# A change to a kernel

A Trainium2 kernel in raw Bass. Each change is traced through the code before it is run; then its result is given, and at the end why.

## The inputs

From the reference program:

~~~python
kernel_name = 'mk_lm_tower_d1_tok_ids256_r4_0626ef'
~~~

The reference program's inputs, by name, type and shape:

~~~text
x: int32 [8, 256]
L0_tok_emb: float32 [50257, 64]
L0_tok_W: float32 [64, 64, 9]
L0_tok_b: float32 [64]
L0_attn_W_ih_0: float32 [256, 64]
L0_attn_W_hh_0: float32 [256, 256]
L0_attn_b_ih_0: float32 [256]
L0_attn_b_hh_0: float32 [256]
L0_attn_W_ih_1: float32 [256, 256]
L0_attn_W_hh_1: float32 [256, 256]
L0_attn_b_ih_1: float32 [256]
L0_attn_b_hh_1: float32 [256]
L0_attn_fc_w: float32 [64, 256]
L0_attn_fc_b: float32 [64]
L0_ffn_router_w: float32 [8, 64]
L0_ffn_w1: float32 [8, 64, 64]
L0_ffn_b1: float32 [8, 64]
L0_ffn_w2: float32 [8, 64, 64]
L0_ffn_b2: float32 [8, 64]
~~~

## The kernel

This version passes the check below. Lines that stand in the diff are not repeated here, as marked.

~~~python
import concourse.bass as bass
from concourse import mybir
from contextlib import ExitStack
F32 = mybir.dt.float32
BF16 = mybir.dt.bfloat16
I32 = mybir.dt.int32
U32 = mybir.dt.uint32
ALU = mybir.AluOpType
ACT = mybir.ActivationFunctionType
AX = mybir.AxisListType
BATCH, TIME = 8, 256
VOCAB, D, TAPS = 50257, 64, 9
HID = 256
EXPERTS = 8
HALO = TAPS // 2
PAD = 2 * HALO
STEPS = 16
# ... lines 18 to 24 stand in the diff
FT = (WIN + 127) // 128
PAIRS = EXPERTS // 2
EPS = 1e-5
def hi(ap):
    return ap.bitcast(BF16)[..., 1::2]
def build(nc, ids, table, conv_w, conv_b, wih0, whh0, bih0, bhh0, wih1, whh1, bih1, bhh1,
          fc_w, fc_b, router, w1, b1, w2, b2, ident, sel, expert_no, out):
    out_v = out.rearrange("b t d -> t b d")
    with ExitStack() as ctx:
        def sb(name, shape, dt=F32):
            return ctx.enter_context(nc.sbuf_tensor(name, shape, dt))
        def bank(name):
            return ctx.enter_context(nc.psum_tensor(name, [128, 512], F32))
# ... lines 38 to 45 stand in the diff
        conv_sb = sb("conv_sb", [128, FT, D])
        fc_sb = sb("fc_sb", [128, KT, D])
        conv_bias = sb("conv_bias", [D, 1])
        fc_bias = sb("fc_bias", [D, 1])
        router_sb = sb("router_sb", [D, EXPERTS])
        w1_sb = sb("w1_sb", [D + 1, EXPERTS * D])
        w2_sb = sb("w2_sb", [128, PAIRS, D])
        b2_sb = sb("b2_sb", [EXPERTS, D])
        id_sb = sb("id_sb", [128, 128])
        sel_f = sb("sel_f", [PARTS * EXPERTS, PAIRS * 128])
        sel_sb = sb("sel_sb", [PARTS * EXPERTS, PAIRS * 128], BF16)
        eno_sb = sb("eno_sb", [128, EXPERTS])
        ones = sb("ones", [1, SUB * BATCH], BF16)
        half_neg = sb("half_neg", [128, 1])
        warm = sb("warm", [1, 1])
        ids_sb = sb("ids_sb", [TOK, TILES], I32)
        start_f = sb("start_f", [TOK, TILES])
        start_row = sb("start_row", [TOK, TILES], U32)
        row_now = sb("row_now", [TOK, 1], U32)
        window = sb("window", [TOK, WIN])
        winT = sb("winT", [128, FT, TOK])
        convT = sb("convT", [D, TOK])
        h_now = sb("h_now", [TOK, D])
        h_all = sb("h_all", [TOK, TILES * D])
# ... lines 70 to 76 stand in the diff
        h2 = sb("h2", [TOK, D])
        xn2 = sb("xn2", [TOK, D + 1])
        x2T = sb("x2T", [D + 1, TOK])
        hx = sb("hx", [TOK, D])
# ... lines 81 to 87 stand in the diff
        c1 = sb("c1", [TOK, EXPERTS])
        c2 = sb("c2", [TOK, EXPERTS])
        comb = sb("comb", [TOK, PARTS, EXPERTS])
        combT = sb("combT", [PARTS * EXPERTS, TOK])
        act = sb("act", [128, PAIRS, TOK])
        actc = sb("actc", [128, PAIRS, TOK])
        yT = sb("yT", [D, TOK])
        o_sb = sb("o_sb", [TOK, D])
        pre = [[bank(f"pre{l}{j}") for j in range(2)] for l in range(2)]
        bank_t, bank_a, bank_f, bank_u = bank("bank_t"), bank("bank_a"), bank("bank_f"), bank("bank_u")
        pre_v = [[p[:, 0:KT * SUB * 24].rearrange("p (m s c) -> p m s c", m=KT, s=SUB) for p in pl] for pl in pre]
        winT_ps = bank_t[:, :].rearrange("p (f t) -> p f t", t=TOK)
        cb_ps = winT_ps
        win4_ps, convT_ps = bank_a[0:64, 0:128], bank_a[0:D, 128:256]
        h_ps, xT_ps = bank_a[:, 256:256 + D], bank_a[0:D + 1, 320:448]
        fcT_ps, h2_ps, x2T_ps = bank_f[0:D, 0:128], bank_f[:, 128:128 + D], bank_f[0:D + 1, 192:320]
        logit_ps, combT_ps = bank_f[:, 320:328], bank_f[0:24, 336:464]
        u_ps = bank_u[:, :].rearrange("p (e t) -> p e t", t=TOK)
        yT_ps, y_ps = bank_u[0:D, 0:128], bank_u[:, 128:128 + D]
        ld_ids, ld_rnn0, ld_rnn1, ld_conv, ld_moe, ld_misc, ld_bias = (
            sem(n) for n in ("ld_ids", "ld_rnn0", "ld_rnn1", "ld_conv", "ld_moe", "ld_misc", "ld_bias"))
        init_done, split0, split1, split_own, moe_ready, starts_ready = (
            sem(n) for n in ("init_done", "split0", "split1", "split_own", "moe_ready", "starts_ready"))
        prod_done = [sem("prod_done0"), sem("prod_done1")]
        sum_done = [sem("sum_done0"), sem("sum_done1")]
        tanh_done = [sem("tanh_done0"), sem("tanh_done1")]
# ... lines 114 to 127 stand in the diff
        block = ctx.enter_context(nc.Block())
        FULL = dict(gather=True, l0=True, l1_old=True, l1_new=True, a=True, f1=True, f2=True)
        def only(**k):
            return {**dict.fromkeys(FULL, False), **k}
        FIRST = [(-1, only(a=True, gather=True)), (0, only(l0=True, l1_new=True, a=True, gather=True)),
                 (1, {**FULL, "f2": False}), (2, FULL)]
        LAST = [(TILES - 2, {**FULL, "gather": False}), (TILES - 1, {**FULL, "a": False, "gather": False}), (TILES, only(l1_old=True, f1=True, f2=True)),
                (TILES + 1, only(f2=True))]
        LOOP = (3, TILES - 2)
        def periods(eng, body):
            for i, has in FIRST:
                body(i, has)
            with eng.Fori(*LOOP) as i:
                body(i, FULL)
            for i, has in LAST:
                body(i, has)
        def reach(eng, semaphore, value):
            if isinstance(value, int) and value <= 0:
# ... lines 146 to 151 stand in the diff
        def l1_here(has, s):
            return has["l1_old"] if s < LAG else has["l1_new"]
        @block.sync
# ... lines 155 to 166 stand in the diff
            sp.dma_start(bias1[0:1, 0, :], bih1).then_inc(ld_rnn1, 16)
            sp.dma_start(b1_tmp[:], bhh1).then_inc(ld_rnn1, 16)
            sp.dma_start(w1_sb[0:D, :], w1).then_inc(ld_moe, 16)
            sp.dma_start(w1_sb[D:D + 1, :], b1).then_inc(ld_moe, 16)
            sp.dma_start(w2_sb[:], w2.rearrange("(g p) d -> p g d", p=128)).then_inc(ld_moe, 16)
            sp.dma_start(b2_sb[:], b2).then_inc(ld_moe, 16)
            sp.dma_start(router_sb[:], router).then_inc(ld_moe, 16)
            sp.dma_start(sel_f[:], sel).then_inc(ld_moe, 16)
            sp.dma_start(eno_sb[:], expert_no).then_inc(ld_moe, 16)
            def store(t):
                sp.wait_ge(o_done, t + 1)
                sp.dma_start(out_v[bass.ds(t * STEPS, STEPS), :, :], o_sb[:]).then_inc(stored, 16)
            with sp.Fori(0, TILES) as t:
                store(t)
            sp.wait_ge(stored, 16 * TILES)
        @block.gpsimd
        def _(pool):
            nc.gpsimd.memset(half_neg[:], -0.5).then_inc(init_done, 1)
            nc.gpsimd.memset(xn[:, D:D + 1], 1.0).then_inc(init_done, 1)
            nc.gpsimd.memset(xn2[:, D:D + 1], 1.0).then_inc(init_done, 1)
            pool.wait_ge(init_done, 6)
            pool.wait_ge(starts_ready, 1)
            def gather(t):
                reach(pool, win_t, t)
                reach(pool, gathered, 16 * t)
                nc.gpsimd.tensor_copy(row_now[:], start_row[:, bass.ds(t, 1)])
                pool.drain()
                pool.indirect_dma_start(out=window[:, :], out_offset=None, in_=table,
                                        in_offset=bass.IndirectOffsetOnAxis(ap=row_now[:, 0:1], axis=0)
# ... lines 196 to 203 stand in the diff
                    reach(pool, rw_done, t)
                    nc.gpsimd.tensor_tensor(gap[:, 0:1], top[:, 0:1], top[:, 1:2], ALU.subtract)
                    nc.gpsimd.tensor_tensor(gap[:, 1:2], top[:, 1:2], top[:, 0:1], ALU.subtract).then_inc(gap_done, 1)
                    waits_apart(pool, (topi_done, t + 1), (rw_done, t + 1))
                    nc.gpsimd.tensor_scalar(share[:], rw[:], 0.5, 0.5, ALU.mult, ALU.add).then_inc(share_done, 1)
                    waits_apart(pool, (share_done, t + 1))
                    nc.gpsimd.tensor_scalar(c1[:], eno_sb[:], top_f[:, 0:1], share[:, 0:1], ALU.is_equal, ALU.mult)
                    nc.gpsimd.tensor_scalar(c2[:], eno_sb[:], top_f[:, 1:2], share[:, 1:2], ALU.is_equal, ALU.mult).then_inc(c12, 1)
# ... lines 212 to 217 stand in the diff
                    nc.gpsimd.tensor_copy(h_all[:, bass.ds(t * D, D)], h_now[:]).then_inc(h_saved, 1)
                    waits_apart(pool, (st1, t + 1))
                    nc.gpsimd.tensor_scalar(ve1[:], mv1[:, 1:2], EPS, None, ALU.add).then_inc(var1, 1)
                    pool.wait_ge(var1, t + 1)
                    nc.gpsimd.tensor_tensor(rs1[:], ve1[:], half_neg[:], ALU.pow).then_inc(rs1_done, 1)
                    waits_apart(pool, (xT_t, t), (rs1_done, t + 1))
                    nc.gpsimd.tensor_scalar(xn[:, 0:D], h_now[:], mv1[:, 0:1], rs1[:], ALU.subtract, ALU.mult).then_inc(xn_done, 1)
                if has["f1"]:
                    t = i - 1
                    waits_apart(pool, (st2, t + 1))
                    nc.gpsimd.tensor_scalar(ve2[:], mv2[:, 1:2], EPS, None, ALU.add).then_inc(var2, 1)
                    pool.wait_ge(var2, t + 1)
                    nc.gpsimd.tensor_tensor(rs2[:], ve2[:], half_neg[:], ALU.pow).then_inc(rs2_done, 1)
                    waits_apart(pool, (x2T_t, t), (rs2_done, t + 1))
                    nc.gpsimd.tensor_scalar(xn2[:, 0:D], h2[:], mv2[:, 0:1], rs2[:], ALU.subtract, ALU.mult).then_inc(xn2_done, 1)
                    pool.wait_ge(xn2_done, t + 1)
                    reach(pool, o_done, t)
                    nc.gpsimd.tensor_tensor(hx[:], h2[:], xn2[:, 0:D], ALU.add).then_inc(hx_done, 1)
            periods(pool, body)
        @block.scalar
        def _(ac):
            ac.dma_start(conv_sb[:, 0:FT - 1, :], conv_w[0:(FT - 1) * 128, :].rearrange("(f p) d -> p f d", p=128)).then_inc(ld_conv, 16)
            ac.dma_start(conv_sb[0:WIN - (FT - 1) * 128, FT - 1, :], conv_w[(FT - 1) * 128:WIN, :]).then_inc(ld_conv, 16)
            ac.dma_start(fc_sb[:], fc_w.rearrange("(k p) d -> p k d", p=128)).then_inc(ld_conv, 16)
            ac.dma_start(conv_bias[:], conv_b).then_inc(ld_misc, 16)
            ac.dma_start(fc_bias[:], fc_b).then_inc(ld_misc, 16)
            ac.wait_ge(init_done, 6)
            nc.scalar.activation(warm[:], half_neg[0:1, :], ACT.Gelu)
            ac.wait_ge(ld_misc, 32)
            def tanh(l, i, s, slot):
                ac.wait_ge(sum_done[l], 16 * i + (s + 1 - LAG * l))
                nc.scalar.activation(hid[l][:, slot, :, 0, :], z[l][:], ACT.Tanh).then_inc(tanh_done[l], 1)
            def filler(i, has, s, b):
# ... lines 251 to 295 stand in the diff
                for s in range(STEPS):
                    if has["l0"]:
                        tanh(0, i, s, s)
                    filler(i, has, s, 0)
                    if l1_here(has, s):
                        tanh(1, i, s, (s - LAG) % STEPS)
                    filler(i, has, s, 1)
            periods(ac, body)
        @block.vector
        def _(dve):
            for l in range(2):
                nc.vector.memset(hid[l][:, STEPS - 1], 0.0).then_inc(init_done, 1)
            nc.vector.memset(ones[:], 1.0).then_inc(init_done, 1)
            dve.wait_ge(ld_ids, 16)
            nc.vector.tensor_scalar(start_f[:], ids_sb[:], float(-HALO), float(VOCAB - 1 + HALO), ALU.max, ALU.min).then_inc(split_own, 1)
            dve.wait_ge(split_own, 1)
            nc.vector.tensor_scalar(start_row[:], start_f[:], float(PAD - HALO), None, ALU.add).then_inc(starts_ready, 1)
            own = [1]
            def split(w, done):
                for p in (1, 2):
                    ins = nc.vector.tensor_tensor(w[:, p, :], w[:, p - 1, :], hi(w[:, p - 1, :]), ALU.subtract)
                    if p == 1:
                        own[0] += 1
                        ins.then_inc(split_own, 1)
# ... lines 320 to 329 stand in the diff
                dve.wait_ge(ld_rnn1, 64)
                nc.vector.tensor_tensor(bias1[:, 0, :], bias1[:, 0, :], b1_tmp[:], ALU.add).then_inc(split_own, 1)
# ... lines 332 to 338 stand in the diff
            def count(l, i, s):
                return 16 * i + (s + 1 - LAG * l)
            def add_groups(l, i, s, slot):
                dve.wait_ge(prod_done[l], count(l, i, s))
# ... lines 343 to 412 stand in the diff
                        nc.vector.tensor_tensor(o_sb[:], y_ps, hx[:], ALU.add).then_inc(o_done, 1)
            def body(i, has):
                for s in range(STEPS):
# ... lines 416 to 429 stand in the diff
        @block.tensor
        def _(pe):
            mm = nc.tensor.matmul
            pe.wait_ge(init_done, 6)
            pe.wait_ge(ld_conv, 64)
            def recurrent(l, i, s, slot):
                reach(pe, state_ready[l], 16 * i + (s - LAG * l))
                prev = (slot - 1) % STEPS
                for k in range(KT):
                    moving = hi(hid[l][:, prev, k].rearrange("p c b -> p (c b)"))
                    for m in range(KT):
                        for p in range(PARTS):
                            w = hi(whh_sb[l][:, p, k * HID + m * 128:k * HID + m * 128 + 128])
                            last = mm(pre_v[l][slot // SUB][:, m, slot % SUB, :], w, moving,
# ... lines 444 to 463 stand in the diff
                              hid[1][:, j * SUB:(j + 1) * SUB, k, 0, :],
# ... lines 465 to 559 stand in the diff
                for s in range(STEPS):
                    if has["l0"]:
                        recurrent(0, i, s, s)
                    filler(i, has, s, 0)
                    if l1_here(has, s):
                        recurrent(1, i, s, (s - LAG) % STEPS)
                    filler(i, has, s, 1)
            periods(pe, body)
_NAMES = ["ids", "table", "conv_w", "conv_b", "wih0", "whh0", "bih0", "bhh0", "wih1", "whh1", "bih1", "bhh1",
          "fc_w", "fc_b", "router", "w1", "b1", "w2", "b2", "ident", "sel", "expert_no"]
def kernel(**inputs):
    import numpy as np
    import concourse.bacc as bacc
    from concourse.bass_utils import run_bass_kernel_spmd
    v = {k: np.asarray(a) for k, a in inputs.items()}
    emb = v["L0_tok_emb"]
    selector = np.zeros((PARTS, EXPERTS, PAIRS, 2, D), np.float32)
    for e in range(EXPERTS):
        selector[:, e, e // 2, e % 2, :] = 1.0
    a = {
        "ids": v["x"].T.reshape(TILES, TOK).T,
        "table": np.concatenate([np.repeat(emb[:1], PAD, 0), emb, np.repeat(emb[-1:], PAD, 0)]),
        "conv_w": v["L0_tok_W"].transpose(2, 1, 0).reshape(WIN, D),
        "conv_b": v["L0_tok_b"].reshape(D, 1),
        "wih0": v["L0_attn_W_ih_0"].T, "whh0": v["L0_attn_W_hh_0"].T,
        "bih0": v["L0_attn_b_ih_0"].reshape(1, HID), "bhh0": v["L0_attn_b_hh_0"].reshape(1, HID),
        "wih1": v["L0_attn_W_ih_1"].T, "whh1": v["L0_attn_W_hh_1"].T,
        "bih1": v["L0_attn_b_ih_1"].reshape(1, HID), "bhh1": v["L0_attn_b_hh_1"].reshape(1, HID),
        "fc_w": v["L0_attn_fc_w"].T, "fc_b": v["L0_attn_fc_b"].reshape(D, 1),
        "router": v["L0_ffn_router_w"].T,
        "w1": v["L0_ffn_w1"].transpose(1, 0, 2).reshape(D, EXPERTS * D), "b1": v["L0_ffn_b1"].reshape(1, EXPERTS * D),
        "w2": v["L0_ffn_w2"].reshape(EXPERTS * D, D), "b2": v["L0_ffn_b2"],
        "ident": np.eye(128, dtype=np.float32),
        "sel": selector.reshape(PARTS * EXPERTS, PAIRS * 128),
        "expert_no": np.tile(np.arange(EXPERTS, dtype=np.float32), (TOK, 1)),
    }
    nc = bacc.Bacc("TRN2", target_bir_lowering=False, num_devices=1)
    arrays, args = {}, []
    for name in _NAMES:
        x = np.ascontiguousarray(a[name])
        arrays[f"in_{name}"] = x
        args.append(nc.dram_tensor(f"in_{name}", x.shape, mybir.dt.from_np(x.dtype), kind="ExternalInput").ap())
    out = nc.dram_tensor("out", (BATCH, TIME, D), F32, kind="ExternalOutput").ap()
    build(nc, *args, out)
    r = run_bass_kernel_spmd(nc, [arrays], core_ids=[0])
    return r.results[0]["out"]
~~~

## The check

Each version is built for the chip and then run in the instruction-level simulator with its race detector on. The run must end, and the outputs must be finite and agree with the reference within bounds. A version can fail by a data race, a semaphore race, a deadlock, NaN or inf, wrong values, a read of memory that it has not written, or a refusal by the build. The simulator fills memory that was never written with NaN and refuses most reads of bytes that still belong to an earlier tile.

## Change 1, to the kernel above

~~~diff
--- before.py
+++ after.py
@@ -18,7 +18,7 @@
 TOK = STEPS * BATCH
 TILES = TIME // STEPS
 SUB = 8
-LAG = SUB + 1
+LAG = SUB + 2
 PARTS = 3
 KT = HID // 128
 WIN = TAPS * D
@@ -38,8 +38,8 @@
         def sem(name):
             return ctx.enter_context(nc.semaphore(name))
         whh_sb = [sb(f"whh{l}", [128, PARTS, KT * HID]) for l in range(2)]
-        wih1_sb = sb("wih1_sb", [128, PARTS, KT * HID])
-        wih0_sb = sb("wih0_sb", [D + 1, PARTS, HID])
+        wih1_sb = sb("wih1_sb", [128, KT * HID])
+        wih0_sb = sb("wih0_sb", [D + 1, HID])
         bias1 = sb("bias1", [1, PARTS, HID])
         b_tmp = sb("b_tmp", [D + 1, HID])
         b1_tmp = sb("b1_tmp", [1, HID])
@@ -70,7 +70,7 @@
         stats1, mv1, ve1, rs1 = sb("stats1", [TOK, 6]), sb("mv1", [TOK, 2]), sb("ve1", [TOK, 1]), sb("rs1", [TOK, 1])
         stats2, mv2, ve2, rs2 = sb("stats2", [TOK, 6]), sb("mv2", [TOK, 2]), sb("ve2", [TOK, 1]), sb("rs2", [TOK, 1])
         xn = sb("xn", [TOK, D + 1])
-        xT = sb("xT", [D + 1, STEPS, PARTS, BATCH])
+        xT = sb("xT", [D + 1, STEPS * BATCH])
         hid = [sb(f"hid{l}", [128, STEPS, KT, PARTS, BATCH]) for l in range(2)]
         z = [sb(f"z{l}", [128, KT, BATCH]) for l in range(2)]
         fcT = sb("fcT", [D, TOK])
@@ -81,7 +81,6 @@
         top = sb("top", [TOK, 8])
         top_i = sb("top_i", [TOK, 8], U32)
         top_f = sb("top_f", [TOK, 2])
-        logit = sb("logit", [TOK, EXPERTS])
         gap = sb("gap", [TOK, 2])
         rw = sb("rw", [TOK, 2])
         share = sb("share", [TOK, 2])
@@ -114,14 +113,14 @@
         rest_done = [sem("rest_done0"), sem("rest_done1")]
         state_ready = [sem("state_ready0"), sem("state_ready1")]
         (gathered, win_t, win_sb, conv_done, conv_sb_done, h_t, h_sb, st1a, st1, var1, rs1_done, xn_done,
-         xT_t, xT_sb, xT_rest, xT_done) = (sem(n) for n in (
+         xT_t, xT_sb) = (sem(n) for n in (
              "gathered", "win_t", "win_sb", "conv_done", "conv_sb_done", "h_t", "h_sb", "st1a", "st1", "var1",
-             "rs1_done", "xn_done", "xT_t", "xT_sb", "xT_rest", "xT_done"))
+             "rs1_done", "xn_done", "xT_t", "xT_sb"))
         (fc_done, fc_sb_done, h2_t, h2_done, st2a, st2, var2, rs2_done, xn2_done, x2T_t, x2T_sb, logit_done, hx_done,
-         logit_sb, top_done, topi_done, gap_done, rw_done, c12, comb_hi, comb_rest, comb_done, combT_t, combT_sb,
+         top_done, topi_done, gap_done, rw_done, c12, comb_hi, comb_rest, comb_done, combT_t, combT_sb,
          u_done, cb_done, index_done, act_done, actc_done, y_done, yT_sb, y_t, o_done, stored) = (sem(n) for n in (
              "fc_done", "fc_sb_done", "h2_t", "h2_done", "st2a", "st2", "var2", "rs2_done", "xn2_done", "x2T_t", "x2T_sb",
-             "logit_done", "hx_done", "logit_sb", "top_done", "topi_done", "gap_done", "rw_done", "c12", "comb_hi",
+             "logit_done", "hx_done", "top_done", "topi_done", "gap_done", "rw_done", "c12", "comb_hi",
              "comb_rest", "comb_done", "combT_t", "combT_sb", "u_done", "cb_done", "index_done", "act_done", "actc_done",
              "y_done", "yT_sb", "y_t", "o_done", "stored"))
         h_saved, share_done = sem("h_saved"), sem("share_done")
@@ -146,6 +145,7 @@
                 return
             eng.wait_ge(semaphore, value)
         def waits_apart(eng, *waits):
+            waits = [(semaphore, v if isinstance(v, int) else eng.to_reg(v)) for semaphore, v in waits]
             eng.wait_ge(init_done, 6)
             for semaphore, value in waits:
                 reach(eng, semaphore, value)
@@ -155,12 +155,12 @@
         def _(sp):
             sp.dma_start(ids_sb[:], ids).then_inc(ld_ids, 16)
             sp.dma_start(id_sb[:], ident).then_inc(ld_conv, 16)
-            sp.dma_start(wih0_sb[0:D, 0, :], wih0).then_inc(ld_bias, 16)
-            sp.dma_start(wih0_sb[D:D + 1, 0, :], bih0).then_inc(ld_bias, 16)
+            sp.dma_start(wih0_sb[0:D, :], wih0).then_inc(ld_bias, 16)
+            sp.dma_start(wih0_sb[D:D + 1, :], bih0).then_inc(ld_bias, 16)
             sp.dma_start(b_tmp[D:D + 1, :], bhh0).then_inc(ld_bias, 16)
             sp.dma_start(whh_sb[0][:, 0, :].rearrange("p (k m) -> p k m", k=KT),
                          whh0.rearrange("(k p) m -> p k m", p=128)).then_inc(ld_rnn0, 16)
-            sp.dma_start(wih1_sb[:, 0, :].rearrange("p (k m) -> p k m", k=KT),
+            sp.dma_start(wih1_sb[:].rearrange("p (k m) -> p k m", k=KT),
                          wih1.rearrange("(k p) m -> p k m", p=128)).then_inc(ld_rnn1, 16)
             sp.dma_start(whh_sb[1][:, 0, :].rearrange("p (k m) -> p k m", k=KT),
                          whh1.rearrange("(k p) m -> p k m", p=128)).then_inc(ld_rnn1, 16)
@@ -196,8 +196,6 @@
                                         ).then_inc(gathered, 16)
             gather(0)
             def body(i, has):
-                if has["gather"]:
-                    gather(i + 2)
                 if has["f2"]:
                     t = i - 2
                     pool.wait_ge(top_done, t + 1)
@@ -212,6 +210,8 @@
                     pool.wait_ge(c12, t + 1)
                     reach(pool, combT_t, t)
                     nc.gpsimd.tensor_tensor(comb[:, 0, :], c1[:], c2[:], ALU.add).then_inc(comb_hi, 1)
+                if has["gather"]:
+                    gather(i + 2)
                 if has["a"]:
                     t = i + 1
                     pool.wait_ge(h_sb, t + 1)
@@ -251,45 +251,46 @@
                 at = (s, b)
                 if has["a"]:
                     t = i + 1
-                    if at in ((2, 0), (2, 1)):
-                        k = 2 * b
+                    if at == (4, 1):
                         ac.wait_ge(win_t, t + 1)
-                        nc.scalar.copy(winT[:, k:k + 2, :], winT_ps[:, k:k + 2, :]).then_inc(win_sb, 1)
-                    if at == (3, 0):
+                        nc.scalar.copy(winT[:, 0:2, :], winT_ps[:, 0:2, :]).then_inc(win_sb, 1)
+                    if at == (5, 0):
+                        nc.scalar.copy(winT[:, 2:4, :], winT_ps[:, 2:4, :]).then_inc(win_sb, 1)
+                    if at == (5, 1):
                         nc.scalar.copy(winT[0:64, 4, :], win4_ps).then_inc(win_sb, 1)
-                    if at == (8, 1):
+                    if at == (7, 0):
                         ac.wait_ge(conv_done, t + 1)
                         nc.scalar.activation(convT[:], convT_ps, ACT.Identity, bias=conv_bias[:]).then_inc(conv_sb_done, 1)
-                    if at == (9, 1):
+                    if at == (8, 0):
                         ac.wait_ge(h_t, t + 1)
                         reach(ac, xn_done, t)
                         nc.scalar.copy(h_now[:], h_ps).then_inc(h_sb, 1)
                     if at == (12, 1):
                         ac.wait_ge(xT_t, t + 1)
-                        nc.scalar.copy(xT[:, :, 0, :], xT_ps.rearrange("p (s b) -> p s b", b=BATCH)).then_inc(xT_sb, 1)
+                        nc.scalar.copy(xT[:], xT_ps).then_inc(xT_sb, 1)
                 if has["f1"]:
                     t = i - 1
-                    if at == (10, 0):
+                    if at == (11, 0):
                         ac.wait_ge(fc_done, t + 1)
                         nc.scalar.activation(fcT[:], fcT_ps, ACT.Identity, bias=fc_bias[:]).then_inc(fc_sb_done, 1)
-                    if at == (14, 1):
+                if has["f2"]:
+                    t = i - 2
+                    if at == (0, 0):
                         ac.wait_ge(x2T_t, t + 1)
                         nc.scalar.copy(x2T[:], x2T_ps).then_inc(x2T_sb, 1)
-                if has["f2"]:
-                    t = i - 2
-                    if at == (1, 1):
+                    if at == (4, 0):
                         ac.wait_ge(gap_done, t + 1)
-                        reach(ac, c12, t)
+                        reach(ac, share_done, t)
                         nc.scalar.activation(rw[:], gap[:], ACT.Tanh, scale=0.5).then_inc(rw_done, 1)
-                    if at == (5, 0):
-                        ac.wait_ge(combT_t, t + 1)
-                        nc.scalar.copy(combT[:], combT_ps).then_inc(combT_sb, 1)
-                    if at in ((5, 1), (6, 0), (6, 1), (7, 0)):
-                        g = (s * 2 + b) - 11
+                    if at in ((6, 0), (6, 1), (7, 1), (8, 1)):
+                        g = ((6, 0), (6, 1), (7, 1), (8, 1)).index(at)
                         if g == 0:
                             ac.wait_ge(u_done, t + 1)
                         nc.scalar.activation(act[:, g, :], u_ps[:, g, :], ACT.Gelu).then_inc(act_done, 1)
-                    if at == (13, 0):
+                    if at == (9, 0):
+                        ac.wait_ge(combT_t, t + 1)
+                        nc.scalar.copy(combT[:], combT_ps).then_inc(combT_sb, 1)
+                    if at == (14, 0):
                         ac.wait_ge(y_done, t + 1)
                         nc.scalar.copy(yT[:], yT_ps).then_inc(yT_sb, 1)
             def body(i, has):
@@ -320,10 +321,8 @@
                         dve.wait_ge(split_own, own[0])
                 ins.then_inc(done, 1)
             dve.wait_ge(ld_bias, 48)
-            nc.vector.tensor_tensor(wih0_sb[D:D + 1, 0, :], wih0_sb[D:D + 1, 0, :], b_tmp[D:D + 1, :], ALU.add).then_inc(split_own, 1)
+            nc.vector.tensor_tensor(wih0_sb[D:D + 1, :], wih0_sb[D:D + 1, :], b_tmp[D:D + 1, :], ALU.add).then_inc(split_own, 1)
             own[0] += 1
-            dve.wait_ge(split_own, own[0])
-            split(wih0_sb, split0)
             dve.wait_ge(ld_rnn0, 16)
             split(whh_sb[0], split0)
             def prepare_late():
@@ -332,7 +331,6 @@
                 own[0] += 1
                 dve.wait_ge(split_own, own[0])
                 split(bias1, split1)
-                split(wih1_sb, split1)
                 split(whh_sb[1], split1)
                 dve.wait_ge(ld_moe, 16 * 7)
                 nc.vector.tensor_copy(sel_sb[:], sel_f[:]).then_inc(moe_ready, 1)
@@ -343,70 +341,61 @@
                 nc.vector.tensor_reduce(
                     z[l][:], pre_v[l][slot // SUB][:, :, slot % SUB, :].rearrange("p m (c b) -> p m b c", c=PARTS),
                     axis=AX.X, op=ALU.add).then_inc(sum_done[l], 1)
-            def split_state(l, i, s, slot):
-                dve.wait_ge(tanh_done[l], count(l, i, s))
+            def split_state(l, i, s, slot, second):
                 h = hid[l][:, slot]
-                nc.vector.tensor_tensor(h[:, :, 1, :], h[:, :, 0, :], hi(h[:, :, 0, :]), ALU.subtract).then_inc(rest_done[l], 1)
-                dve.wait_ge(rest_done[l], count(l, i, s))
-                nc.vector.tensor_tensor(h[:, :, 2, :], h[:, :, 1, :], hi(h[:, :, 1, :]), ALU.subtract).then_inc(state_ready[l], 1)
+                if not second:
+                    dve.wait_ge(tanh_done[l], count(l, i, s))
+                    nc.vector.tensor_tensor(h[:, :, 1, :], h[:, :, 0, :], hi(h[:, :, 0, :]), ALU.subtract).then_inc(rest_done[l], 1)
+                else:
+                    dve.wait_ge(rest_done[l], count(l, i, s))
+                    nc.vector.tensor_tensor(h[:, :, 2, :], h[:, :, 1, :], hi(h[:, :, 1, :]), ALU.subtract).then_inc(state_ready[l], 1)
             def filler(i, has, s, b):
                 at = (s, b)
                 if has["a"]:
                     t = i + 1
-                    if at == (10, 0):
+                    if at == (9, 0):
                         dve.wait_ge(h_sb, t + 1)
                         reach(dve, xn_done, t)
                         nc.vector.bn_stats(stats1[:], h_now[:]).then_inc(st1a, 1)
-                    if at == (10, 1):
+                    if at == (9, 1):
                         waits_apart(dve, (st1a, t + 1))
                         nc.vector.bn_aggr(mv1[:], stats1[:]).then_inc(st1, 1)
-                    if at == (13, 0):
-                        dve.wait_ge(xT_sb, t + 1)
-                        nc.vector.tensor_tensor(xT[:, :, 1, :], xT[:, :, 0, :], hi(xT[:, :, 0, :]), ALU.subtract).then_inc(xT_rest, 1)
-                    if at == (13, 1):
-                        dve.wait_ge(xT_rest, t + 1)
-                        nc.vector.tensor_tensor(xT[:, :, 2, :], xT[:, :, 1, :], hi(xT[:, :, 1, :]), ALU.subtract).then_inc(xT_done, 1)
                 if has["f1"]:
                     t = i - 1
-                    if at == (11, 0):
+                    if at == (12, 1):
                         dve.wait_ge(h2_t, t + 1)
                         reach(dve, hx_done, t)
                         dve.wait_ge(h_saved, t + 1)
                         nc.vector.tensor_tensor(h2[:], h2_ps, h_all[:, bass.ds(t * D, D)], ALU.add).then_inc(h2_done, 1)
-                    if at == (11, 1):
+                    if at == (13, 0):
                         dve.wait_ge(h2_done, t + 1)
                         nc.vector.bn_stats(stats2[:], h2[:]).then_inc(st2a, 1)
-                    if at == (12, 0):
+                    if at == (13, 1):
                         waits_apart(dve, (st2a, t + 1))
                         nc.vector.bn_aggr(mv2[:], stats2[:]).then_inc(st2, 1)
                 if has["f2"]:
                     t = i - 2
-                    if at == (0, 0):
-                        dve.wait_ge(logit_done, t + 1)
-                        reach(dve, gap_done, t)
-                        nc.vector.tensor_copy(logit[:], logit_ps).then_inc(logit_sb, 1)
-                        waits_apart(dve, (logit_sb, t + 1))
-                        nc.vector.max(top[:], logit[:]).then_inc(top_done, 1)
-                    if at == (0, 1):
+                    if at == (2, 1):
+                        waits_apart(dve, (logit_done, t + 1))
+                        nc.vector.max(top[:], logit_ps).then_inc(top_done, 1)
+                    if at == (3, 0):
                         waits_apart(dve, (top_done, t + 1))
-                        nc.vector.max_index(top_i[:], top[:], logit[:]).then_inc(index_done, 1)
-                    if at == (1, 0):
+                        nc.vector.max_index(top_i[:], top[:], logit_ps).then_inc(index_done, 1)
+                    if at == (3, 1):
                         dve.wait_ge(index_done, t + 1)
-                        reach(dve, c12, t)
                         nc.vector.tensor_copy(top_f[:], top_i[:, 0:2]).then_inc(topi_done, 1)
-                    if at == (3, 0):
+                    if at == (6, 0):
                         dve.wait_ge(comb_hi, t + 1)
                         nc.vector.tensor_tensor(comb[:, 1, :], comb[:, 0, :], hi(comb[:, 0, :]), ALU.subtract).then_inc(comb_rest, 1)
-                    if at == (3, 1):
+                    if at == (6, 1):
                         dve.wait_ge(comb_rest, t + 1)
                         nc.vector.tensor_tensor(comb[:, 2, :], comb[:, 1, :], hi(comb[:, 1, :]), ALU.subtract).then_inc(comb_done, 1)
-                    k = 2 * s + b
-                    if 13 <= k < 17:
-                        g = k - 13
+                    g = 2 * s + b - 21
+                    if 0 <= g < PAIRS:
                         dve.wait_ge(act_done, PAIRS * t + (g + 1))
                         dve.wait_ge(cb_done, t + 1)
                         nc.vector.tensor_tensor(actc[:, g, :], act[:, g, :], cb_ps[:, g, :], ALU.mult).then_inc(actc_done, 1)
-                    if at == (14, 0):
+                    if at == (15, 0):
                         dve.wait_ge(y_t, t + 1)
                         dve.wait_ge(hx_done, t + 1)
                         reach(dve, stored, 16 * t)
@@ -416,14 +405,17 @@
                     slot1 = (s - LAG) % STEPS
                     if has["l0"]:
                         add_groups(0, i, s, s)
+                    if l1_here(has, s - 1):
+                        split_state(1, i, s - 1, (slot1 - 1) % STEPS, 1)
                     filler(i, has, s, 0)
                     if has["l0"]:
-                        split_state(0, i, s, s)
+                        split_state(0, i, s, s, 0)
+                        split_state(0, i, s, s, 1)
                     if l1_here(has, s):
                         add_groups(1, i, s, slot1)
                     filler(i, has, s, 1)
                     if l1_here(has, s):
-                        split_state(1, i, s, slot1)
+                        split_state(1, i, s, slot1, 0)
                 if isinstance(i, int) and i == -1:
                     prepare_late()
             periods(dve, body)
@@ -444,20 +436,16 @@
                                       start=False, stop=(k == KT - 1 and p == PARTS - 1), skip_group_check=True)
                 last.then_inc(prod_done[l], 1)
             def input0(j, m):
-                moving = hi(xT[:, j * SUB:(j + 1) * SUB].rearrange("p s c b -> p (s c b)"))
-                for p in range(PARTS):
-                    mm(pre_v[0][j][:, m].rearrange("p s c -> p (s c)"), hi(wih0_sb[:, p, m * 128:m * 128 + 128]),
-                       moving, start=(m == 0 and p == 0), stop=False, skip_group_check=True)
-            def input1(j, m):
-                dst = pre_v[1][j][:, m]
-                for k in range(KT):
-                    moving = hi(hid[0][:, j * SUB:(j + 1) * SUB, k].rearrange("p s c b -> p s (c b)"))
+                mm(pre_v[0][j][:, m, :, 0:BATCH], wih0_sb[:, m * 128:m * 128 + 128],
+                   xT[:, j * SUB * BATCH:(j + 1) * SUB * BATCH], start=(m == 0), stop=False, skip_group_check=True)
+            def input1(j, m, k):
+                dst = pre_v[1][j][:, m, :, 0:BATCH]
+                mm(dst, wih1_sb[:, k * HID + m * 128:k * HID + m * 128 + 128],
+                   hid[0][:, j * SUB:(j + 1) * SUB, k, 0, :], start=(m == 0 and k == 0), stop=False, skip_group_check=True)
+                if k == KT - 1:
                     for p in range(PARTS):
-                        mm(dst, hi(wih1_sb[:, p, k * HID + m * 128:k * HID + m * 128 + 128]), moving,
-                           start=(m == 0 and k == 0 and p == 0), stop=False, skip_group_check=True)
-                for p in range(PARTS):
-                    mm(dst[:, :, 0:BATCH], hi(bias1[:, p, m * 128:m * 128 + 128]),
-                       ones[:].rearrange("p (s b) -> p s b", b=BATCH), start=False, stop=False, skip_group_check=True)
+                        mm(dst, hi(bias1[:, p, m * 128:m * 128 + 128]),
+                           ones[:].rearrange("p (s b) -> p s b", b=BATCH), start=False, stop=False, skip_group_check=True)
             def fc(i, j):
                 for k in range(KT):
                     last = mm(fcT_ps[:, j * SUB * BATCH:(j + 1) * SUB * BATCH], fc_sb[:, k, :],
@@ -465,95 +453,102 @@
                               start=(k == 0), stop=(k == KT - 1), skip_group_check=True)
                 return last
             def filler(i, has, s, b):
+                w = 2 * s + b
                 at = (s, b)
-                if at == (0, 0) and has["l1_old"]:
-                    if isinstance(i, int) and i == TILES:
+                if w < 4 and has["l1_old"]:
+                    if isinstance(i, int) and i == TILES and w == 0:
                         pe.wait_ge(state_ready[0], 16 * TILES)
-                    input1(1, 0)
-                if at == (0, 1) and has["l1_old"]:
-                    input1(1, 1)
-                if s == 8 and has["l1_new"]:
-                    if isinstance(i, int) and i == 0 and b == 0:
-                        pe.wait_ge(split1, 3)
-                    input1(0, b)
+                    input1(1, w // 2, w % 2)
+                if 16 <= w < 20 and has["l1_new"]:
+                    if isinstance(i, int) and i == 0 and w == 16:
+                        pe.wait_ge(split1, 2)
+                    if w == 16:
+                        pe.wait_ge(state_ready[0], 16 * i + SUB)
+                    input1(0, w // 2 - 8, w % 2)
                 if at == (2, 1) and has["l0"]:
                     input0(1, 0)
-                if at == (3, 0) and has["l0"]:
+                if at == (5, 1) and has["l0"]:
                     input0(1, 1)
                 if has["a"]:
                     t = i + 1
-                    if at == (1, 0):
-                        pe.wait_ge(gathered, 16 * (t + 1))
-                        for f in range(3):
-                            nc.tensor.transpose(winT_ps[:, f, :], window[:, f * 128:(f + 1) * 128], id_sb[:])
-                    if at == (1, 1):
-                        nc.tensor.transpose(winT_ps[:, 3, :], window[:, 384:512], id_sb[:])
-                        nc.tensor.transpose(win4_ps, window[:, 512:576], id_sb[:]).then_inc(win_t, 1)
-                    k = 2 * s + b - 11
-                    if 0 <= k < FT:
-                        if k == 0:
+                    f = 2 * (w - 6)
+                    if 0 <= f < FT:
+                        if f == 0:
+                            pe.wait_ge(gathered, 16 * (t + 1))
+                        for f in range(f, min(f + 2, FT)):
+                            rows = min(128, WIN - f * 128)
+                            dst = winT_ps[:, f, :] if f < FT - 1 else win4_ps
+                            last = nc.tensor.transpose(dst, window[:, f * 128:f * 128 + rows], id_sb[:])
+                        if f == FT - 1:
+                            last.then_inc(win_t, 1)
+                    f = 2 * (w - 12)
+                    if 0 <= f < FT:
+                        if f == 0:
                             pe.wait_ge(win_sb, 3 * (t + 1))
-                        rows = 128 if k < FT - 1 else WIN - (FT - 1) * 128
-                        last = mm(convT_ps, conv_sb[0:rows, k, :], winT[0:rows, k, :], start=(k == 0), stop=(k == FT - 1))
-                        if k == FT - 1:
+                        for f in range(f, min(f + 2, FT)):
+                            rows = min(128, WIN - f * 128)
+                            last = mm(convT_ps, conv_sb[0:rows, f, :], winT[0:rows, f, :], start=(f == 0), stop=(f == FT - 1))
+                        if f == FT - 1:
                             last.then_inc(conv_done, 1)
-                    if at == (9, 0):
+                    if at == (7, 1):
                         waits_apart(pe, (conv_sb_done, t + 1))
                         nc.tensor.transpose(h_ps, convT[:], id_sb[0:D, 0:D]).then_inc(h_t, 1)
                     if at == (12, 0):
                         pe.wait_ge(xn_done, t + 1)
                         nc.tensor.transpose(xT_ps, xn[:], id_sb[:]).then_inc(xT_t, 1)
-                    if at == (14, 1):
-                        pe.wait_ge(xT_done, t + 1)
+                    if at == (14, 0):
+                        pe.wait_ge(xT_sb, t + 1)
                         if isinstance(i, int) and i == -1:
-                            pe.wait_ge(split0, 2)
+                            pe.wait_ge(split_own, 2)
+                            pe.wait_ge(split0, 1)
                         input0(0, 0)
                     if at == (15, 0):
                         input0(0, 1)
                 if has["f1"]:
                     t = i - 1
-                    if at == (2, 0):
+                    if at == (4, 0):
+                        reach(pe, index_done, i - 1)
                         fc(i, 0)
-                    if at == (9, 1):
+                    if at == (10, 1):
                         pe.wait_ge(state_ready[1], 16 * (t + 1))
                         fc(i, 1).then_inc(fc_done, 1)
-                    if at == (10, 1):
+                    if at == (11, 1):
                         waits_apart(pe, (fc_sb_done, t + 1))
                         nc.tensor.transpose(h2_ps, fcT[:], id_sb[0:D, 0:D]).then_inc(h2_t, 1)
-                    if at == (14, 0):
+                    if at == (15, 1):
                         pe.wait_ge(xn2_done, t + 1)
                         nc.tensor.transpose(x2T_ps, xn2[:], id_sb[:]).then_inc(x2T_t, 1)
-                    if at == (15, 1):
+                if has["f2"]:
+                    t = i - 2
+                    if at == (2, 0):
                         pe.wait_ge(x2T_sb, t + 1)
-                        if isinstance(i, int) and i == 1:
+                        if isinstance(i, int) and i == 2:
                             pe.wait_ge(ld_moe, 16 * 7)
                             pe.wait_ge(moe_ready, 1)
                         mm(logit_ps, x2T[0:D, :], router_sb[:], start=True, stop=True).then_inc(logit_done, 1)
-                if has["f2"]:
-                    t = i - 2
-                    if at in ((3, 1), (4, 0), (4, 1), (5, 0)):
-                        g = 2 * s + b - 7
-                        if g == 0:
+                    if w in (9, 10):
+                        if w == 9:
                             reach(pe, o_done, t)
-                        last = mm(u_ps[:, g, :], w1_sb[:, g * 128:(g + 1) * 128], x2T[:], start=True, stop=True)
-                        if g == PAIRS - 1:
+                        for g in range(2 * (w - 9), 2 * (w - 9) + 2):
+                            last = mm(u_ps[:, g, :], w1_sb[:, g * 128:(g + 1) * 128], x2T[:], start=True, stop=True)
+                        if w == 10:
                             last.then_inc(u_done, 1)
-                    if at == (4, 1):
+                    if at == (7, 0):
                         pe.wait_ge(comb_done, t + 1)
                         nc.tensor.transpose(combT_ps, comb[:].rearrange("p c e -> p (c e)"), id_sb[:]).then_inc(combT_t, 1)
-                    if at == (6, 0):
+                    if at == (10, 0):
                         pe.wait_ge(combT_sb, t + 1)
                         for g in range(PAIRS):
                             last = mm(cb_ps[:, g, :], sel_sb[:, g * 128:(g + 1) * 128], hi(combT[:]), start=True, stop=True)
                         last.then_inc(cb_done, 1)
-                    k = 2 * s + b - 20
-                    if 0 <= k < PAIRS:
-                        if k == 0:
+                    if w in (25, 26):
+                        if w == 25:
                             pe.wait_ge(actc_done, PAIRS * (t + 1))
-                        mm(yT_ps, w2_sb[:, k, :], actc[:, k, :], start=(k == 0), stop=False)
-                    if k == PAIRS:
+                        for g in range(2 * (w - 25), 2 * (w - 25) + 2):
+                            mm(yT_ps, w2_sb[:, g, :], actc[:, g, :], start=(g == 0), stop=False)
+                    if w == 27:
                         mm(yT_ps, b2_sb[:], combT[0:EXPERTS, :], start=False, stop=True).then_inc(y_done, 1)
-                    if at == (13, 1):
+                    if at == (14, 1):
                         waits_apart(pe, (yT_sb, t + 1))
                         nc.tensor.transpose(y_ps, yT[:], id_sb[0:D, 0:D]).then_inc(y_t, 1)
             def body(i, has):
~~~

### Trace

1. Hunks in order.
- `LAG` 9 → 10: layer-1 slots and counts.
- `wih1_sb`, `wih0_sb`, `xT` lose the PARTS axis; `logit` and the semaphores `xT_rest`, `xT_done`, `logit_sb` go.
- `waits_apart` puts loop values through `eng.to_reg`.
- Sync loads follow the new shapes.
- Pool: `gather(i + 2)` moves behind the f2 block (`window`, `row_now`).
- ScalarE: fillers retimed; the `x2T` copy moves to f2; the `rw` wait goes from `c12` to `share_done`.
- VectorE: two `split` calls go (`split0` ends at 1, `split1` at 2); `split_state` is halved; `max` and `max_index` read `logit_ps`; waits on `gap_done` and `c12` go; `actc` at w = 21..24.
- TensorE: fp32 `input0`/`input1` into columns 0:8 of each 24-group; fillers retimed over bank_t, bank_a, bank_f, bank_u.

2. Deferred second half of `split_state(1, ...)`. It runs under `l1_here(has, s - 1)`. At s = 0 this tests -1 < 10, so `has["l1_old"]` of the current period, and stands for step 15 of the period before.
- i = 0: `l1_old` False, nothing pending. First halves run for s = 10..15 (`rest_done[1]` 1..6); second halves at s = 11..15 serve steps 10..14.
- i = 1, s = 0: wait `count(1, 1, -1)` = 16 + 0 - 10 = 6, met by step 15 of i = 0; slot (6 - 1) = 5 = (15 - 10).
- s = 10: `l1_here(9)` is `l1_old`, correct. i = 16: seconds at s = 0..10 serve steps -1..9.
Total of `state_ready[1]`: 5 + 15·16 + 11 = 256, equal to the final `pe.wait_ge(state_ready[1], 16 * (t + 1))` with t = 15. `recurrent(1, i, s)` needs 16i + s - 10, supplied by the second half issued in VectorE step s behind `add_groups(0, s)`, whose product TensorE issues before `recurrent(1, s)`. No cycle.

3. Start-up waits. `split_own`: 1 from `start_f`, 2 from the bias add; `pe.wait_ge(split_own, 2)` therefore covers row D of `wih0_sb`, and both increments come from one queue. `split0 >= 1` now means `whh_sb[0]`; `split1 >= 2` means `bias1` and `whh_sb[1]`, behind `ld_rnn1 >= 64`, which also covers `wih1_sb`.

4. PSUM accumulation in `pre`. `input0(j, 0)` has `start=True` and writes only columns 0:8 per step. Do columns 8:24 hold stale sums? The Trainium skill, "PSUM — Partial Sum Buffer", states that a first matmul clears the written-bits of the whole bank, and later matmuls overwrite where the bit is clear. So the first recurrent matmul (k = 0, p = 0) adds on 0:8 and overwrites 8:24. All 24 columns are written before the reduce.
Bank timing, layer 1: `pre[1][1]` serves steps s = 2..9. `input1(1, ...)` runs at w = 0..3; w = 3 precedes `recurrent(1, s=2)`. `pre[1][0]` serves s = 10..15, 0, 1; `input1(0, ...)` at w = 16..19 precedes s = 10. Old contents were reduced at s = 1 and s = 9, and later `state_ready[1]` waits follow those. Sources: slots 0..7 of `hid[0]` need `state_ready[0] >= 16i + 8`, waited at w = 16. `hid[0]` slot 8 is rewritten at s = 8, long after w = 3.

5. `fc(i, 0)` at (4,0) reads `hid[1]` slots 0..7. Slot 7 is made at s = 1, count 16i - 8; `recurrent(1, i, 2)` waits 16i - 8. Slot 0 is rewritten at s = 10. `fc(i, 1)` at (10,1) reads slots 8..15, finished at s = 9, under its wait; slot 8 is rewritten in the next period.

6. bank_f. `x2T_ps` is written at (15,1) of period i - 1, copied by ScalarE at (0,0); the logit matmul waits `x2T_sb`. `max` waits `logit_done`; `fc(i, 0)` waits `index_done >= i - 1`, which is t + 1 for t = i - 2. For i = 1 the value is 0 and no f2 runs. The `start=True` of the logit matmul falls before the fc group opens. `combT_ps` is transposed at (7,0), between `fc(i, 0)` and `fc(i, 1)`; each half restarts with `start=(k == 0)` and only bits are cleared. ScalarE reads `combT_ps` at (9,0); TensorE waits `combT_sb` at (10,0), before `fc(i, 1)` at (10,1). `h2_ps` read at VectorE (12,1) precedes `xn2_done`, awaited at (15,1). One PSUM tensor input per instruction in `max` and `max_index`: `top` is SBUF.

7. Removed VectorE waits. `max` overwrites `top`, read by the two Pool `gap` ops of t - 1; `top_f` is read by `c1`, `c2`. VectorE waited `comb_hi >= t` at (6,0) of the previous period. `comb_hi` follows `pool.wait_ge(c12)`, and `share` followed `rw_done`, which followed `gap_done` on ScalarE. Both writes are ordered through that chain. `rw` is read only by `share`, so `share_done >= t` is the right guard.

8. bank_t. Window transposes at w = 6, 7; the earlier reader is `actc` on `cb_ps` in the previous period, awaited by TensorE at w = 25. ScalarE copies at (4,1), (5,0) after `win_t`; TensorE waits `win_sb` at w = 12, before `cb_ps` is written at (10,0). `winT` is rewritten after `win_t`; the previous conv matmuls were awaited through `conv_done`. FT = 5: f = 0, 2, 4 give pairs (0,1), (2,3), (4); w = 9 gives f = 6, out.

9. bank_a: `win4_ps` w = 8, read (5,1), conv at w = 12 behind `win_sb`; `conv_sb_done`, then `h_t`, `h_sb` → `xn_done` → `xT_t` → `xT_sb`. Serial. `xT` is read by `input0(1, 1)` at (5,1) and rewritten after `xT_t` at (12,0), which completes later in matmul order as the Trainium skill, "TensorE: Matmul & The Clock Gate", states.

10. bank_u: `u_ps` at w = 9, 10 behind `o_done >= t`; Gelu through (8,1); `yT_ps` at w = 25 behind `actc_done`, which follows `act_done`. `x2T` is rewritten after the next `x2T_t`. `combT`, read at w = 27, is rewritten after the next `combT_t`.

11. Deadlock search on Pool. Order in period i: f2, gather(i + 2), a, f1. The f2 block needs `top_done` (VectorE (2,1)), `topi_done` (3,1), `rw_done` (ScalarE (4,0), needing `gap_done`). VectorE (6,0) needs `comb_hi`, available by then. `gather(i + 2)` needs `win_t >= i + 2`, posted at TensorE (4,0) of the same period with t = i + 1; that needs `gathered >= 16(i + 2)`, from the previous period's gather. The last gather is i = 13, tile 15. The a block needs `h_sb` at (8,0) and `st1` at (9,1), and feeds TensorE (12,0). f1 needs `st2` at (13,1) and feeds TensorE (15,1). `hx` waits `o_done >= t = i - 1`, posted at VectorE (15,0) of period i, which needs `hx_done >= i - 1` from the previous period and `y_t` at (14,1). VectorE (12,1) needs `hx_done >= t`, also from the previous period. Every wait points backward in the schedule.

12. Period 17 has no recurrence to pace it; each f2 step carries its own wait, and `fc` is absent. The body of `eng.to_reg` and its register use are not among the printed lines. SBUF shrinks. The fp32 matmuls have fp32 on both operands, with K = 65 and K = 128.

13. Weighing. No printed line leaves an access unordered or a count short. The riskiest new access is VectorE reading `logit_ps` in bank_f while TensorE is about to write `fcT_ps` in the same bank; `reach(pe, index_done, i - 1)` closes it. Residual doubt lies in `to_reg` at build and the strided fp32 matmul output. The forecast is a pass.

Verdict before the run: it passes the check (chance of passing: 70 in 100).

### Result

The version passed the check.

## Why change 1 passed

A near version failed with a data race:

~~~text
PsumBankConflict: PSUM bank conflict (core 0): PE WRITE(bank_f) and the earlier DVE READ(bank_f) both use PSUM bank 6, partitions 0-31, and nothing orders them: the earlier instruction is DVE instruction #1748 and engine PE is only synchronized with DVE instructions through #1747.
Prior Instruction I-2423 : DVE MaxIndex wait:S[top_done]>=15 out=[dt.uint32@top_i_set:[[8, 128], [1, 8]]] in=[dt.float32@top_set:[[8, 128], [1, 8]], dt.float32@bank_f_set+320:[[512, 128], [1, 8]]]  update:S[index_done]++1
[cut]
~~~

From that version to this one:

~~~diff
--- before.py
+++ after.py
@@ -146,4 +146,5 @@
             eng.wait_ge(semaphore, value)
         def waits_apart(eng, *waits):
+            waits = [(semaphore, v if isinstance(v, int) else eng.to_reg(v)) for semaphore, v in waits]
             eng.wait_ge(init_done, 6)
             for semaphore, value in waits:
@@ -507,4 +508,5 @@
                     t = i - 1
                     if at == (4, 0):
+                        reach(pe, index_done, i - 1)
                         fc(i, 0)
                     if at == (10, 1):
~~~

The change drops the SBUF copy `logit`, so `max` and `max_index` read `logit_ps = bank_f[:, 320:328]` directly at (2,1) and (3,0). At (4,0), `fc(i, 0)` writes `fcT_ps = bank_f[0:D, 0:128]`: other columns, same bank, overlapping quadrants. The deciding rule comes from the Trainium skill, "PSUM — Partial Sum Buffer": two engines on one bank and quadrant collide even at disjoint columns, raising an error and mostly corrupting the read.

`reach(pe, index_done, i - 1)` keeps it right: with t = i - 2 it equals t + 1, the increment of that period's `max_index`.

The near version lacks that line. Its message names the reader: MaxIndex I-2423 on `bank_f_set+320`, waiting `top_done>=15`, so t = 14, i = 16 = TILES. The writer is given only as "PE WRITE(bank_f)", and in the printed code the first TensorE write to bank_f after the logit matmul of period 16 is `fc(16, 0)` at (4,0). In periods with layer 0, `recurrent(0, i, 4)` waits `state_ready[0] >= 16i + 4`, posted on VectorE behind (3,0). Period 16 has no `l0`; the last wait before (4,0) is `state_ready[1] >= 249`, posted at s = 3 just ahead of `max_index`, which fits #1747 against #1748.

The kernel before the change read `logit_ps` at (0,0) and ran `fc(i, 0)` at (2,0), behind `recurrent(1, i, 1)`, whose `state_ready[1]` came from later in VectorE's step 0. On a chip: not run.

The trace in hindsight. The forecast was right. Step 6 decided it: `fc(i, 0)` waits `index_done >= i - 1`, which is t + 1; step 13 ranked that access as the riskiest. The trace did not locate period 16, without layer 0, as the place where the line is needed.

The total 5 + 15·16 + 11 = 256 of step 2 recounts.

Steps 12 and 13 left `eng.to_reg` open as unprinted. The result settles that `to_reg` and the strided fp32 matmul output build and simulate correctly; their behaviour on a chip is not run.

To carry over. When a change makes VectorE read a PSUM region directly or later, find the next TensorE write to any column of that bank and the wait that orders it. Check this in the tail periods too, where the recurrence waits that cover it in the loop are absent.
